# A change to a kernel

A Trainium2 kernel in raw Bass. Each change is traced through the code before it is run; then its result is given, and at the end why.

## The inputs

From the reference program:

~~~python
kernel_name = 'mk_decoder_preln_d2_seqx_r8_a91ad9'
~~~

The reference program's inputs, by name, type and shape:

~~~text
x: float32 [4, 256, 256]
itok_BxS_13_99985: int32 [4, 256]
ctx_2048: float32 [4, 256, 256]
L0_attn_Wq: float32 [256, 256]
L0_attn_bq: float32 [256]
L0_attn_Wk: float32 [64, 256]
L0_attn_bk: float32 [64]
L0_attn_Wv: float32 [64, 256]
L0_attn_bv: float32 [64]
L0_attn_Wo: float32 [256, 256]
L0_attn_bo: float32 [256]
L0_ffn_gate_w: float32 [8, 256]
L0_ffn_w1: float32 [8, 256, 352]
L0_ffn_w2: float32 [8, 176, 256]
L0_ffn_sw1: float32 [176, 256]
L0_ffn_sw2: float32 [176, 256]
L0_ffn_sw3: float32 [256, 176]
L1_attn_in_proj_w: float32 [2112, 256]
L1_attn_conv1d_weight: float32 [1536, 1, 4]
L1_attn_conv1d_bias: float32 [1536]
L1_attn_z_bias: float32 [512]
L1_attn_D: float32 [64]
L1_attn_out_proj_w: float32 [256, 512]
L1_ffn_gate_weight: float32 [8, 256]
L1_ffn_gate_up_weights: float32 [8, 352, 256]
L1_ffn_down_weights: float32 [8, 256, 176]
L1_ffn_shared_gate_up: float32 [704, 256]
L1_ffn_shared_down: float32 [256, 352]
~~~

## The kernel

This version passes the check below. Parts that the changes do not touch are left out, as marked.

~~~python
from contextlib import ExitStack
import numpy as np
import concourse.bass as bass
from concourse import mybir
ALU = mybir.AluOpType
ACT = mybir.ActivationFunctionType
AX = mybir.AxisListType
F32 = mybir.dt.float32
F32R = mybir.dt.float32r
BF16 = mybir.dt.bfloat16
I32 = mybir.dt.int32
U32 = mybir.dt.uint32
P = 128
B, L, D = 4, 256, 256
TOK = B * L
NT = L // P
KD = D // P
EPS = 1e-5
NH, HD = 16, 16
NKV = 4
QSCALE = HD ** -0.5
NEG = -1e30
SLOTS = 6
KQ = SLOTS * HD
VW = 32
VOCAB, E0 = 12500, 4
DVE_EXPERTS = 3
PER_EXPERT = VOCAB // E0
NE, FE = 8, 176
HALF = TOK // 2
TH = HALF // P
ROUTED = NE * FE // P
SHARED = {"C": 2, "F": 3}
EARLY = KD * (384 + D) + E0 * KD * D + E0 * TOK // 2
AHEAD = 2
DOWN_LAG = 2
WCOLS = KD * 2 * P + D
DI, NS, NG, NV = 512, 64, 8, 64
PV = DI // NV
CONV = DI + 2 * NG * NS
CT = CONV // P
KS = 4
NB = 12
HG = 4
NHG = NV // HG
LAG = 3
RR = 3 + 3 * HG
RA = HG // 2 * 3 * NHG
def schedule(stages):
    steps = []
    after = {s: stages[i + 1] if i + 1 < len(stages) else None for i, s in enumerate(stages)}
    def norm(s, b):
        if after[s] is not None:
            steps.append(("ln", after[s], b))
    def turn(s, b):
        if s is not None and s != "E":
            steps.append(("lt", s, b))
    for b in range(B):
        steps.append(("ln", stages[0], b))
        turn(stages[0], b)
    late, last_norm = [], []
    if stages[0] == "B":
        steps.append(("tokens", "B", 0))
    for s in stages:
        steps.append(("switch", s, 0))
        nxt = after[s]
        if s in "AE":
            steps.extend(("qkv_mm", s, (0, t)) for t in range(NT))
            steps.extend(("qkv_split", s, (0, t)) for t in range(NT))
            while late:
                turn(*late.pop(0))
            steps.extend(("qkv_mm", s, (1, t)) for t in range(NT))
            steps.append(("stack_t", s, 0))
# ... lines 74 to 127 left out
        elif s in "CF":
            for hf in range(2):
# ... lines 130 to 132 left out
                        steps.extend(("w_split", s, j) for j in range(AHEAD))
                    steps.append(("gate", s, 0))
                for j in range(n + DOWN_LAG):
                    if j == 1:
                        steps.append(("cw_t", s, hf))
                    if j == 3:
                        while late:
                            turn(*late.pop(0))
                    steps.append(("moe", s, (hf, j)))
                    if j == n - 3 and hf == 0:
                        steps.append(("gate", s, 1))
                    if j < n:
                        steps.append(("a_split", s, (hf, j)))
                        if hf * n + j + AHEAD < 2 * n:
                            steps.append(("w_split", s, hf * n + j + AHEAD))
                steps.append(("moe_y", s, hf))
                for b in (2 * hf, 2 * hf + 1):
                    norm(s, b)
                    late.append((nxt, b))
        elif s == "D":
            for i in range(CT // 2):
                steps.append(("din", s, (0, i)))
                if i:
                    steps.append(("th", s, (0, i - 1)))
                    steps.append(("silu", s, (0, i - 1)))
                if i == 1:
                    while late:
                        turn(*late.pop(0))
                    steps.append(("dt_in", s, 0))
                for k in range(1, KS):
                    steps.append(("tap", s, (0, i, k)))
                if i:
                    steps.append((("dt", "acum", "at", "dz", "ddt")[i - 1], s, 0))
            steps.append(("th", s, (0, CT // 2 - 1)))
            steps.append(("silu", s, (0, CT // 2 - 1)))
            for kind in ("zs", "xt", "cb"):
                steps.append((kind, s, 0))
            units = B * NT
            for u in range(units + 1):
                b, c = divmod(u, NT)
                beside = {}
                if u:
                    beside[LAG] = [("y_t", s, u - 1)]
                    beside[LAG + 1] = [("dy_t", s, u - 1)]
                    beside[LAG + 3] = [("dy", s, u - 1)]
                if u < units:
                    beside.setdefault(1, []).append(("state", s, u))
                if u < units and b + 1 < B:
                    for i in range(3):
                        pair = (b + 1, 3 * c + i)
                        beside.setdefault(3 * i, []).append(("din", s, pair))
                        for k in range(1, KS):
                            beside.setdefault(3 * i + k, []).append(("tap", s, (*pair, k)))
                        beside.setdefault(3 * i + 4, []).append(("th", s, pair))
                        beside.setdefault(3 * i + 5, []).append(("silu", s, pair))
                if u + 1 < units:
                    for hg, kind in ((7, "dz"), (9, "at"), (10, "zs"), (12, "xt"), (13, "cb")):
                        beside.setdefault(hg, []).append((kind, s, u + 1))
                for hg in range(NHG if u < units else LAG + 4):
                    if u < units:
                        steps.append(("ssd", s, (u, hg)))
                    elif hg == 0:
                        steps.append(("ssd_end", s, units))
                    steps.extend(beside.get(hg, []))
                if c == 0 and b:
                    if b == B and nxt == "E":
                        last_norm.append(("ln", nxt, b - 1))
                    else:
                        norm(s, b - 1)
                    if b > 1:
                        turn(nxt, b - 2)
            turn(nxt, B - 2)
            late.append((nxt, B - 1))
    return steps
def number(steps):
    at = {r: {} for r in "TVAOGWY"}
    def fill(ring, *key):
        at[ring][key] = len(at[ring])
    for kind, s, i in steps:
        if kind in ("lt", "m_t", "gate", "cw_t", "dt_in", "at", "dy_t"):
            fill("T", kind, s, i)
        if kind == "dz":
            fill("V", kind, s, i)
        if kind == "acum":
            for k in range(2):
                fill("T", kind, s, k)
        if kind == "qkv_mm" and s == "A":
            fill("V", kind, s, *i)
# ... lines 221 to 240 left out
            fill("G", kind, s, *i)
            if i[1] >= SHARED[s]:
                fill("W", kind, s, *i)
        if kind == "b_y":
            fill("Y", s, i)
        if kind == "moe_y":
            for b in (2 * i, 2 * i + 1):
                fill("Y", s, b)
        if kind == "din":
            fill("A", kind, s, *i)
        if kind == "xt":
            fill("A", kind, s, i, 0)
            if i % 2 == 0:
                fill("A", kind, s, i, 1)
        if kind == "cb":
            for par in range(2):
                fill("V", kind, s, i, par)
        if kind == "ssd":
            fill("A", kind, s, *i)
# ... lines 260 to 269 left out
def decoder(nc, A, out, stages="ABCDEF"):
    steps = schedule(stages)
    at = number(steps)
    with ExitStack() as ctx:
        def sb(name, shape, dt=F32):
            return ctx.enter_context(nc.sbuf_tensor("s_" + name, shape, dt))
        def ps(name):
            return ctx.enter_context(nc.psum_tensor(name, [P, 512], F32))
        def sem(name):
            return ctx.enter_context(nc.semaphore(name))
        bank = [ps(f"bank{i}") for i in range(8)]
        V = bank[0:2]
        AR = [bank[2], bank[3], bank[6]]
        O = bank[4:6]
        T = bank[7]
        G = bank[0:4]
        CW = bank[4]
        Y = bank[5:7]
# ... lines 288 to 308 left out
        NW = 3
# ... lines 310 to 328 left out
        ARENA = 27200
        with ExitStack() as lent:
            arena = lent.enter_context(nc.sbuf_tensor("s_arena", [P, ARENA], F32))
        NA, NS_ = 4, 4
        moe_words = 4 * HALF + 2 * NA * HALF + 2 * NS_ * WCOLS
        BEFORE = ARENA - 2 * KD * TOK - moe_words
        sb("before", [P, BEFORE])
# ... lines 336 to 341 left out
        def cut(words, dt=F32, parts=P):
            a = arena[0:parts, at_[0]:at_[0] + words]
            at_[0] += words
            assert at_[0] <= ARENA, at_
            return a if dt is F32 else a.bitcast(dt)
        QT = cut(2 * NH * L // 2, BF16).rearrange("p (c h q) -> p c h q", c=2, h=NH)
        KT = cut(2 * NH * L // 2, BF16).rearrange("p (c h q) -> p c h q", c=2, h=NH)
# ... lines 349 to 354 left out
        MT = cut(L // 2, BF16, 2 * NH)
        NPT = 4
        PT = cut(NPT * 512).rearrange("p (c n) -> p c n", c=NPT)
# ... lines 358 to 370 left out
        NRAW = 2
        raw = cut(NRAW * 2 * (KS - 1 + L)).rearrange("p (c i t) -> p c i t", c=NRAW, i=2)
        xs = cut(2 * CT * L).rearrange("p (c i t) -> p c i t", c=2, i=CT)
        zt = cut(DI)
        zs = cut(2 * DI).rearrange("p (c n) -> p c n", c=2)
        NU = B * NT
        ddt = cut(NU * NV)
        dec = cut(NU * NV)
        ap_ = cut(3 * NU * NV // 2, BF16).rearrange("p (u j m g) -> p u j m g", u=NU, j=HG, m=3)
        AT = cut(2 * P // 2, BF16, RA).rearrange("p (i s) -> p i s", i=2)
        nAT = cut(2 * P // 2, BF16, RA).rearrange("p (i s) -> p i s", i=2)
        RS, RZ = NHG * HG * P // 2, NHG * P // 2
# ... lines 383 to 386 left out
        XS = NHG * P
# ... lines 388 to 392 left out
        XD = cut(DI)
        Du = cut(2 * DI).rearrange("p (c n) -> p c n", c=2)
        CBs = cut(2 * NG * P).rearrange("p (c g s) -> p c g s", c=2, g=NG)
        NM = 4
        M = cut(NM * 512).rearrange("p (c n) -> p c n", c=NM)
# ... lines 398 to 403 left out
        def sems(names):
            return [sem(n) for n in names.split()]
        x_in, const_in, attn_in, ctx_in, tok_in, gate_in, mix_in, hot_in = sems(
            "x_in const_in attn_in ctx_in tok_in gate_in mix_in hot_in")
# ... lines 408 to 411 left out
        t_full, t_read, v_full, v_read, a_full, a_read, o_read = sems(
            "t_full t_read v_full v_read a_full a_read o_read")
# ... lines 414 to 421 left out
        raw_cleared, conv_done, tanh_ready, xs_ready = sems("raw_cleared conv_done tanh_ready xs_ready")
        z_tanh, halved = sems("z_tanh halved")
        zs_ready, nab_ready, u_ready, w_ready, ln_ready, dt_ready = sems(
            "zs_ready nab_ready u_ready w_ready ln_ready dt_ready")
        ap_ready, decin_ready, dec_ready, rows_landed = sems("ap_ready decin_ready dec_ready rows_landed")
        xsp_ready = sem("xsp_ready")
        du_ready, xd_ready, m_ready, m_used, yf_ready = sems("du_ready xd_ready m_ready m_used yf_ready")
        first = {s: i for i, s in enumerate(stages)}
        turned = [s for s in stages if s != "E"]
        attns = [s for s in stages if s in "AE"]
        def ln_index(s, b):
            return first[s] * B + b
        def attn_index(s, b):
            return attns.index(s) * B + b
        def xn_of(s, b):
            if s == "E":
                k = sum(t < s for t in turned) % 2
                return xnT[:, k].rearrange("p k t -> p (k t)").rearrange("p (n d) -> p n d", d=D)[:, NT * b:NT * b + NT, :]
            return xn[:, ln_index(s, b) % 2]
        def xnT_of(s):
            return xnT[:, turned.index(s) % 2]
        def added(s, b):
            if s in "AE":
                return attn_added, attn_index(s, b) + 1
            if s in "BCF":
                return y_read, at["Y"][s, b] + 1
            return v_read, at["V"]["dy", s, NT * b + 1] + 1
        def previous(s):
            return added(stages[first[s] - 1], B - 1)
        out_v = out.rearrange("b (t p) d -> p (b t) d", p=P)
        x_v = A["x"].rearrange("b (t p) d -> p (b t) d", p=P)
        ctx_v = A["ctx"].rearrange("b (t p) d -> p (b t) d", p=P)
        def row(name, n):
            return A[name].rearrange("(a n) -> a n", a=1).to_broadcast([P, n])
        block = ctx.enter_context(nc.Block())
        def g_other(s):
            return sum(k[0] == "b_h" for k in at["G"])
        def moe_half(s, hf):
            return 2 * (s == "F" and "C" in first) + hf
        def stage_of(ring, key):
            return key[0] if ring == "Y" else key[1]
        def w_all(s):
            return 2 * (SHARED[s] + ROUTED)
        def stack_end(k, t):
            s = attns[k // B]
            return at["A"]["stack_t", s, k % B, t, 2 if s == "A" else 3]
        @block.sync
        def _(sp):
# ... lines 470 to 482 left out
            sp.dma_start(sel[:, :, :], A["sel"]).then_inc(gate_in, 16)
            sp.dma_start(win[:, :, :], A["win"]).then_inc(mix_in, 16)
            sp.dma_start(wout[:, :, :], A["wout"]).then_inc(mix_in, 16)
            sp.dma_start(convw[:, :, :], A["convw"]).then_inc(mix_in, 16)
            sp.dma_start(zb[:, :], row("zb", DI)).then_inc(mix_in, 16)
            sp.dma_start(dskip[:, :], row("dskip", NV)).then_inc(mix_in, 16)
            sp.dma_start(tri[:, :, :], A["tri"]).then_inc(mix_in, 16)
            for kind, s, i in steps:
                if kind == "m_t":
# ... lines 492 to 527 left out
        def _(pool):
            g = nc.gpsimd
            own = [0]
            def link(ins):
                own[0] += 1
                ins.then_inc(pl, 1)
                pool.wait_ge(pl, own[0])
            link(g.memset(mhalf[:, :], -0.5))
            for kind, s, i in steps:
# ... lines 537 to 547 left out
                elif kind == "qkv_split":
# ... lines 549 to 551 left out
                    for t in (tile,):
                        pool.wait_ge(qk_ready, NT * k + t + 1)
                        if k >= 3:
                            pool.wait_ge(pv_used, 8 * (k - 2))
                        src = qf[:, t, 320:384] if s == "A" else ctxn[:, NT * i + t, :]
                        g.tensor_copy(vaug[:, k % 3, t, 0:nk, 0:HD],
                                      src.rearrange("p (g w) -> p g w", g=nk)).then_inc(v_copied, 1)
                        pool.wait_ge(parts_ready, NT * k + t + 1)
                        st = stk[:, t]
                        g.tensor_copy(st[:, NH:NH + nk, 2:5:2, :],
                                      st[:, NH:NH + nk, 0, :].unsqueeze(2).to_broadcast([P, nk, 2, HD]))
                        g.tensor_copy(st[:, NH:NH + nk, 1, :], st[:, NH:NH + nk, 5, :]).then_inc(stack_ready, 1)
                elif kind == "lt" and s in "CF":
                    pool.wait_ge(t_read, at["T"]["lt", s, i] + 1)
                    if s == "F" and "C" in first:
                        pool.wait_ge(w_used, w_all("C"))
                    n = B * (s == "F" and "C" in first) + i
                    cols = slice(i * L, (i + 1) * L)
                    link(g.tensor_copy(xh[:, :, cols], xnT_of(s)[:, :, cols]))
                    g.tensor_tensor(xl[:, :, cols], xnT_of(s)[:, :, cols], xh[:, :, cols], ALU.subtract).then_inc(x_split, 1)
                elif kind == "w_split":
                    w = (w_all("C") if s == "F" and "C" in first else 0) + i
                    pool.wait_ge(wh_ready, w + 1)
                    g.tensor_tensor(wl[:, w % NS_, :], wmoe[:, w % NW, :], wh[:, w % NS_, :], ALU.subtract).then_inc(wl_ready, 1)
                elif kind == "b_mask":
                    pool.wait_ge(mask_ready, E0 - 2)
                    pool.wait_ge(t_read, at["T"]["lt", s, 2 * i + 1] + 1)
                    for e in range(DVE_EXPERTS, E0):
                        g.tensor_tensor(xm[:, i, e], xnT_of(s)[:, :, i * HALF:(i + 1) * HALF],
                                        mask[:, e, i * HALF:(i + 1) * HALF].unsqueeze(1).to_broadcast([P, KD, HALF]),
                                        ALU.mult).then_inc(xm_pool, 1)
                elif kind == "b_h":
                    pool.wait_ge(g_read, at["G"]["b_h", s, i, KD - 1] + 1)
                    for e in range(DVE_EXPERTS, E0):
                        g.tensor_tensor(xm[:, i, e], hb[:, :, :],
                                        mask[:, e, i * HALF:(i + 1) * HALF].unsqueeze(1).to_broadcast([P, KD, HALF]),
                                        ALU.mult).then_inc(hm_pool, 1)
                elif kind == "switch" and s == "D":
                    if first[s]:
                        pool.wait_ge(*previous(s))
                    g.memset(raw[:, :, :, 0:KS - 1], 0.0).then_inc(raw_cleared, 1)
                    pool.wait_ge(raw_cleared, 1)
                elif kind == "dt":
                    pool.wait_ge(t_read, at["T"]["dt_in", s, i] + 1)
                    link(g.tensor_scalar(t_max, t_a, 0.0, None, ALU.max))
                    link(g.tensor_tensor(t_abs, t_max, t_max, ALU.add))
                    g.tensor_tensor(t_abs, t_abs, t_a, ALU.subtract).then_inc(nab_ready, 1)
                    pool.wait_ge(u_ready, 1)
                    g.tensor_scalar(t_1u, t_u, 1.0, None, ALU.add).then_inc(w_ready, 1)
                    pool.wait_ge(w_ready, 1)
                    link(g.tensor_scalar(t_rest, t_1u, -1.0, None, ALU.add))
                    g.tensor_tensor(t_u, t_u, t_rest, ALU.subtract).then_inc(w_ready, 1)
                    g.memset(xsp[0], 0.0)
                    link(g.memset(xsp[1], 0.0))
                elif kind == "xt":
                    c = i % 2
                    pool.wait_ge(a_read, at["A"]["xt", s, i, 0] + 1)
                    pool.wait_ge(dt_ready, 2)
                    if i >= 2:
                        pool.wait_ge(yf_ready, i - 1)
                    if i >= 2:
                        pool.wait_ge(m_used, NHG * (i - 1))
                    x5 = Xt[:, c, :].rearrange("p (j g q w) -> p g j q w", j=HG, g=HG, w=PV)
                    for h in range(HG):
                        ins = g.tensor_copy(xsp[c][:, :, h, :, h, :], x5[:, :, :, h, :])
                    ins.then_inc(xsp_ready, 1)
                    g.tensor_tensor(Du[:, c, :].rearrange("p (h w) -> p h w", w=PV),
                                    Xt[:, c, :].rearrange("p (h w) -> p h w", w=PV),
                                    ddt[:, i * NV:(i + 1) * NV].unsqueeze(2).to_broadcast([P, NV, PV]), ALU.mult).then_inc(du_ready, 1)
                    if c == 0:
                        pool.wait_ge(dec_ready, 1)
                        if i:
                            pool.wait_ge(t_full, at["T"]["state", s, i - 2] + 1)
                        g.tensor_tensor(XD.rearrange("p (h w) -> p h w", w=PV),
                                        Xt[:, c, :].rearrange("p (h w) -> p h w", w=PV),
                                        dec[:, i * NV:(i + 1) * NV].unsqueeze(2).to_broadcast([P, NV, PV]), ALU.mult).then_inc(xd_ready, 1)
        @block.scalar
        def _(act):
            a = nc.scalar
            own = [0]
            def link(ins):
                own[0] += 1
                ins.then_inc(ac, 1)
                act.wait_ge(ac, own[0])
            def start(s):
                if first[s] and s != "C":
                    act.wait_ge(*previous(s))
            for kind, s, i in steps:
# ... lines 640 to 684 left out
                elif kind == "b_h":
                    for f in range(KD):
                        n = at["G"]["b_h", s, i, f]
                        act.wait_ge(g_full, n + 1)
                        if n >= 2:
                            act.wait_ge(g_read, n - 1)
                        a.activation(sg[:, n % 2, :], G[2 * (n % 2)][:, :], ACT.Silu).then_inc(s_ready, 1)
                elif kind == "gate":
                    act.wait_ge(t_full, at["T"]["gate", s, i] + 1)
                    h = 2 * (s == "F" and "C" in first) + i
                    if h:
                        act.wait_ge(cwp_ready, h)
                    a.copy(lg[:, :, :], T[:, 0:TH * NE].rearrange("p (t e) -> p t e", t=TH)).then_inc(t_read, 1)
                    act.wait_ge(gsub_ready, h + 1)
                    a.activation(g2[:, :, :], g1[:, :, :], ACT.Exp).then_inc(gexp_ready, 1)
                elif kind == "cw_t":
                    act.wait_ge(t_full, at["T"]["cw_t", s, i] + 1)
                    m = [v for (kk, ss, hh, jj), v in at["W"].items() if (ss, hh) < (s, i)]
                    if m:
                        act.wait_ge(cw_full, max(m) + 1)
                    a.copy(cwT[:, :], T[:, :].bitcast(BF16)[0:3 * NE, 0:HALF]).then_inc(t_read, 1)
                elif kind == "moe" and i[1] < SHARED[s] + ROUTED:
                    n = at["G"]["moe", s, i[0], i[1]]
                    act.wait_ge(g_full, n + 1)
                    if n >= 2:
                        act.wait_ge(g_read, n - 1)
                    a.activation(sg_moe[:, n % 2, :], G[2 * (n % 2)][:, :], ACT.Silu).then_inc(s_ready, 1)
                elif kind == "w_split":
                    w = (w_all("C") if s == "F" and "C" in first else 0) + i
                    act.wait_ge(w_in[w % NW], 16 * (w // NW + 1))
                    if w >= NS_:
                        act.wait_ge(w_used, w - NS_ + 1)
                    a.copy(wh[:, w % NS_, :], wmoe[:, w % NW, :]).then_inc(wh_ready, 1)
                elif kind == "a_split":
                    hf, j = i
# ... lines 720 to 722 left out
                        act.wait_ge(g_read, n + 1)
                    else:
                        act.wait_ge(cw_read, at["W"]["moe", s, hf, j] + 1)
                    if w >= NA:
                        act.wait_ge(w_used, w - NA + 1)
                    a.copy(ah[:, w % NA, :], act_[:, w % 2, :]).then_inc(ah_ready, 1)
                elif kind == "din":
                    b, j = i
                    m = b * (CT // 2) + j
                    n = at["A"]["din", s, b, j]
                    act.wait_ge(a_full, n + 1)
                    if m >= NRAW:
                        act.wait_ge(xs_ready, m - NRAW + 1)
                    act.wait_ge(halved, 1)
                    if b >= 2:
                        act.wait_ge(v_read, at["V"]["state", s, NT * (b - 2) + 1, 1] + 1)
                    pair = AR[n % 3][:, :].rearrange("p (i t) -> p i t", i=2)
                    for h in range(2):
                        ct = 2 * j + h
                        a.activation(xs[:, b % 2, ct, :], pair[:, h, :], ACT.Identity,
                                     bias=convw[:, ct, KS:KS + 1], scale=convw[:, ct, KS - 1:KS])
                    a.copy(raw[:, m % NRAW, :, KS - 1:], pair).then_inc(a_read, 1)
                elif kind == "th":
                    b, j = i
                    m = b * (CT // 2) + j
                    act.wait_ge(conv_done, (KS - 1) * (m + 1))
                    a.activation(raw[:, m % NRAW, :, KS - 1:], xs[:, b % 2, 2 * j:2 * j + 2, :], ACT.Tanh
                                 ).then_inc(tanh_ready, 1)
                elif kind == "dt_in":
                    act.wait_ge(t_full, at["T"]["dt_in", s, i] + 1)
                    a.copy(t_a, T[:, :]).then_inc(t_read, 1)
                elif kind == "zs":
                    act.wait_ge(v_read, at["V"]["dz", s, i] + 1)
                    if i >= 2:
                        act.wait_ge(yf_ready, i - 1)
                    a.activation(zs[:, i % 2, :], zt[:, :], ACT.Tanh).then_inc(z_tanh, 1)
                elif kind == "dt":
                    act.wait_ge(nab_ready, 1)
                    a.activation(t_u, t_abs, ACT.Exp, scale=-1.0).then_inc(u_ready, 1)
                    act.wait_ge(w_ready, 1)
                    a.activation(t_abs, t_1u, ACT.Ln).then_inc(ln_ready, 1)
                    act.wait_ge(ln_ready, 1)
                    act.wait_ge(w_ready, 2)
                    a.activation(t_1u, t_abs, ACT.Exp, scale=-1.0).then_inc(ln_ready, 1)
                elif kind == "acum":
                    for k, t in ((0, t_a), (1, t_u)):
                        act.wait_ge(t_full, at["T"]["acum", s, k] + 1)
                        a.copy(t, T[:, :]).then_inc(t_read, 1)
                    act.wait_ge(decin_ready, 1)
                    a.activation(dec, dec, ACT.Exp).then_inc(dec_ready, 1)
                elif kind == "at":
                    act.wait_ge(t_full, at["T"]["at", s, i] + 1)
                    if i:
                        act.wait_ge(rows_landed, 16 * 6 * i)
                    src = T[:, :].bitcast(BF16)[0:RA, 0:2 * P].rearrange("p (i s) -> p i s", i=2)
                    a.copy(AT[:, :, :], src)
                    a.activation(nAT[:, :, :], src, ACT.Copy, scale=-1.0).then_inc(t_read, 1)
                elif kind == "xt":
                    n = at["A"]["xt", s, i, 0]
                    act.wait_ge(a_full, n + 1)
                    if i >= 2:
                        act.wait_ge(xsp_ready, i - 1)
                        act.wait_ge(du_ready, i - 1)
                        act.wait_ge(xd_ready, (i - 2) // 2 + 1)
                    a.copy(Xt[:, i % 2, :], AR[n % 3][:, :]).then_inc(a_read, 1)
                    if i % 2 == 0:
                        n = at["A"]["xt", s, i, 1]
# ... lines 790 to 817 left out
        def _(pe):
            mm = nc.tensor.matmul
            tr = nc.tensor.transpose
            def t_bank(*key):
                if at["T"][key]:
                    pe.wait_ge(t_read, at["T"][key])
                return T
            def v_bank(*key):
                n = at["V"][key]
                if n >= 2:
                    pe.wait_ge(v_read, n - 1)
                return V[n % 2]
            def a_bank(*key):
                n = at["A"][key]
                if n >= 3:
                    pe.wait_ge(a_read, n - 2)
                return AR[n % 3]
            def o_bank(*key):
                n = at["O"][key]
                if n >= 2:
                    pe.wait_ge(o_read, n - 1)
                return O[n % 2]
# ... lines 840 to 853 left out
            for kind, s, i in steps:
# ... lines 855 to 1047 left out
                elif kind == "moe":
# ... lines 1049 to 1051 left out
                    if j < last:
# ... lines 1053 to 1058 left out
                        if j == 0:
                            pe.wait_ge(x_split, B * (s == "F" and "C" in first) + 2 * hf + 2)
                        pe.wait_ge(wl_ready, w + 1)
                        parts = [(a_, b_, k) for a_, b_ in ((wth, xh), (wth, xl), (wtl, xh)) for k in range(KD)]
                        for half, full in ((0, g_full), (1, u_full)):
                            for p_, (a_, b_, k) in enumerate(parts):
                                ins = mm(G[2 * (n % 2) + half][:, :], a_[:, k, half, :], b_[:, k, toks],
                                         start=(p_ == 0), stop=(p_ == len(parts) - 1))
                            ins.then_inc(full, 1)
                        if j >= SHARED[s]:
                            m = at["W"]["moe", s, hf, j]
                            if m:
                                pe.wait_ge(cw_read, m)
                            if j == SHARED[s]:
                                pe.wait_ge(t_read, at["T"]["cw_t", s, hf] + 1)
                            mm(CW[:, :], sel[:, j - SHARED[s], :], cwT[:, :], start=True, stop=True).then_inc(cw_full, 1)
                    if j >= DOWN_LAG:
# ... lines 1076 to 1082 left out
                                pe.wait_ge(y_read, m)
                        for t in range(TH):
                            for p_, (a_, b_) in enumerate(((ah, wh), (al, wh), (ah, wl))):
                                ins = mm(Y[t // NT][:, (t % NT) * D:(t % NT + 1) * D], a_[:, w % NA, t * P:(t + 1) * P],
                                         b_[:, w % NS_, 2 * KD * P:], start=(j == 0 and t % NT == 0 and p_ == 0),
                                         stop=(j == last - 1 and p_ == 2), skip_group_check=True)
                        ins.then_inc(w_used, 1)
                elif kind == "din":
                    b, j = i
                    bk = a_bank("din", s, b, j)
                    pe.wait_ge(t_read, at["T"]["lt", s, b] + 1)
                    for h in range(2):
                        ct = 2 * j + h
                        for k in range(KD):
                            ins = mm(bk[:, h * L:(h + 1) * L], win[:, k, ct * P:(ct + 1) * P],
                                     xnT_of(s)[:, k, b * L:(b + 1) * L], start=(k == 0), stop=(k == KD - 1))
                    ins.then_inc(a_full, 1)
                elif kind == "dz":
                    bk = v_bank("dz", s, i)
                    for k in range(KD):
                        ins = mm(bk[:, :], xnT_of(s)[:, k, i * P:(i + 1) * P], win[:, k, CONV:CONV + DI],
                                 start=(k == 0), stop=(k == KD - 1))
                    ins.then_inc(v_full, 1)
                elif kind == "dt_in":
                    bk = t_bank("dt_in", s, i)
                    pe.wait_ge(t_read, at["T"]["lt", s, B - 1] + 1)
                    for u in range(NU):
                        for k in range(KD):
                            ins = mm(bk[:, u * NV:(u + 1) * NV], xnT_of(s)[:, k, u * P:(u + 1) * P],
                                     win[:, k, CONV + DI:], start=(k == 0), stop=(k == KD - 1))
                    ins.then_inc(t_full, 1)
                elif kind == "acum":
                    pe.wait_ge(dt_ready, 1)
                    for k in range(2):
                        bk = t_bank("acum", s, k)
                        mm(bk[:, :], tri[:, k, :], t_max, start=True, stop=True).then_inc(t_full, 1)
                elif kind == "at":
                    bk = t_bank("at", s, i)
                    pe.wait_ge(ap_ready, 1)
                    for h in range(2):
                        ins = tr(bk[:, :].bitcast(BF16)[0:RA, h * P:(h + 1) * P],
                                 ap_[:, i, 2 * h:2 * h + 2, :, :].rearrange("p j m g -> p (j m g)"), identb[:, :])
                    ins.then_inc(t_full, 1)
                elif kind == "xt":
                    b, c = divmod(i, NT)
                    pe.wait_ge(xs_ready, (CT // 2) * (b + 1))
                    for part in range(2 if c == 0 else 1):
                        bk = a_bank("xt", s, i, part)
                        for k in range(4):
                            ins = tr(bk[:, k * P:(k + 1) * P], xs[:, b % 2, 4 * part + k, c * P:(c + 1) * P], ident[:, :])
                        ins.then_inc(a_full, 1)
                elif kind == "cb":
                    b, c = divmod(i, NT)
# ... lines 1136 to 1193 left out
        def _(dve):
            v = nc.vector
            own = [0]
            def link(ins):
                own[0] += 1
                ins.then_inc(dv, 1)
                dve.wait_ge(dv, own[0])
            dve.wait_ge(x_in, 64)
            for kind, s, i in steps:
# ... lines 1203 to 1375 left out
                        m = at["W"]["moe", s, hf, j]
                        dve.wait_ge(cw_full, m + 1)
                        dve.wait_ge(g_read, n + 1)
                        v.tensor_tensor(act_[:, w % 2, :], act_[:, w % 2, :], CW[:, :], ALU.mult).then_inc(cw_read, 1)
                elif kind == "a_split":
                    hf, j = i
                    w = at["G"]["moe", s, hf, j] - g_other(s)
                    dve.wait_ge(ah_ready, w + 1)
                    v.tensor_tensor(al[:, w % NA, :], act_[:, w % 2, :], ah[:, w % NA, :], ALU.subtract).then_inc(al_ready, 1)
                elif kind == "switch" and s == "D":
                    dve.wait_ge(mix_in, 96)
                    dve.wait_ge(raw_cleared, 1)
                    link(v.tensor_scalar(convw[:, :, :], convw[:, :, :], 0.5, None, ALU.mult))
                    v.tensor_scalar(zb[:, :], zb[:, :], 0.5, None, ALU.mult).then_inc(halved, 1)
                elif kind == "tap":
                    b, j, k = i
                    m = b * (CT // 2) + j
                    if k == 1:
                        dve.wait_ge(a_read, at["A"]["din", s, b, j] + 1)
                    else:
                        dve.wait_ge(conv_done, (KS - 1) * m + k - 1)
                    for h in range(2):
                        ct = 2 * j + h
                        o = xs[:, b % 2, ct, :]
                        ins = v.scalar_tensor_tensor(o, raw[:, m % NRAW, h, KS - 1 - k:KS - 1 - k + L],
                                                     convw[:, ct, KS - 1 - k:KS - k], o, ALU.mult, ALU.add)
                    ins.then_inc(conv_done, 1)
                elif kind == "silu":
                    b, j = i
                    m = b * (CT // 2) + j
                    dve.wait_ge(tanh_ready, m + 1)
                    half = xs[:, b % 2, 2 * j:2 * j + 2, :]
                    v.scalar_tensor_tensor(half, raw[:, m % NRAW, :, KS - 1:], 1.0, half, ALU.add, ALU.mult
                                           ).then_inc(xs_ready, 1)
                elif kind == "dz":
                    n = at["V"]["dz", s, i]
                    dve.wait_ge(v_full, n + 1)
                    v.scalar_tensor_tensor(zt[:, :], V[n % 2][:, :], 0.5, zb[:, :], ALU.mult, ALU.add).then_inc(v_read, 1)
                elif kind == "zs":
                    dve.wait_ge(z_tanh, i + 1)
# ... lines 1416 to 1428 left out
                elif kind == "acum":
                    dve.wait_ge(t_read, at["T"]["acum", s, 1] + 1)
                    cum, last, d3 = (a.rearrange("p (b c h) -> p b c h", c=NT, h=NV) for a in (t_a, t_u, dec))
                    v.tensor_tensor(d3[:, :, 0], last[:, :, 0], cum[:, :, 0], ALU.subtract)
# ... lines 1433 to 1470 left out
                    def quarters(a):
                        return a.rearrange("p (j g f) -> p g j f", j=HG, g=HG)
# ... lines 1473 to 1483 left out
def layouts(inp):
    bf = np.dtype("bfloat16")
    f = {k: np.asarray(v) for k, v in inp.items()}
    def rows(w):
        return np.ascontiguousarray(w.reshape(-1, P, w.shape[1]).transpose(1, 0, 2))
# ... lines 1489 to 1502 left out
    def tiles(gate, up, down, n):
        pad = n * P - gate.shape[1]
        gate, up = (np.pad(w, ((0, 0), (0, pad))).reshape(KD, P, n, P) for w in (gate, up))
        down = np.pad(down, ((0, pad), (0, 0))).reshape(n, P, D)
        gu = np.stack([gate, up], 3).transpose(2, 1, 0, 3, 4).reshape(n, P, 2 * KD * P)
        return np.concatenate([gu, down], 2)
    def cat(w):
        return w.transpose(1, 0, 2).reshape(D, NE * FE)
# ... lines 1511 to 1528 left out
    turn = np.tile(np.cos(theta) + np.sin(theta), (1, 2)).astype(np.float32)
    arrays["rope"] = np.ascontiguousarray(np.concatenate([np.tile(turn * np.float32(QSCALE), (1, NH)), np.tile(turn, (1, NKV))],
                                                         1).reshape(NT, P, -1).transpose(1, 0, 2))
    expert = (np.arange(ROUTED * P) // FE).reshape(ROUTED, P)
    arrays["sel"] = np.tile(expert[None] == np.arange(NE)[:, None, None], (3, 1, 1)).astype(bf)
    arrays["iota"] = np.tile(np.arange(NE, dtype=np.float32), (P, 1))
    arrays["tri"] = np.stack([-(i[:, None] <= i[None, :]).astype(np.float32), -np.ones((P, P), np.float32)], 1)
    arrays["onehot"] = np.tile(np.repeat(np.eye(HG), 3, 0)[:, :, None, None], (1, 1, NHG, P)).astype(bf)
    arrays["ones3"] = np.ones((3, NHG, P)).astype(bf)
    return arrays
def kernel(**inputs):
    import concourse.bacc as bacc
    from concourse.bass_utils import run_bass_kernel_spmd
    nc = bacc.Bacc("TRN2", target_bir_lowering=False, num_devices=1)
    arrays = layouts(inputs)
    args = {n: nc.dram_tensor(f"in_{n}", a.shape, mybir.dt.from_np(a.dtype), kind="ExternalInput").ap()
            for n, a in arrays.items()}
    out = nc.dram_tensor("out_x", (B, L, D), F32, kind="ExternalOutput").ap()
    decoder(nc, args, out)
    r = run_bass_kernel_spmd(nc, [{f"in_{n}": a for n, a in arrays.items()}], core_ids=[0])
    return r.results[0]["out_x"]
~~~

## The check

Each version is built for the chip and then run in the instruction-level simulator with its race detector on. The run must end, and the outputs must be finite and agree with the reference within bounds. A version can fail by a data race, a semaphore race, a deadlock, NaN or inf, wrong values, a read of memory that it has not written, or a refusal by the build. The simulator fills memory that was never written with NaN and refuses most reads of bytes that still belong to an earlier tile.

## Change 1, to the kernel above

~~~diff
--- before.py
+++ after.py
@@ -43,6 +43,9 @@
 NB = 12
 HG = 4
 NHG = NV // HG
+PAIRS = CT // 2
+BESIDE_C = 6
+FIRST_PAIRS = 9
 LAG = 3
 RR = 3 + 3 * HG
 RA = HG // 2 * 3 * NHG
@@ -59,8 +62,17 @@
         steps.append(("ln", stages[0], b))
         turn(stages[0], b)
     late, last_norm = [], []
+    pairs = {}
+    beside_c = BESIDE_C if "D" in stages and stages[stages.index("D") - 1:stages.index("D")] == "C" else 0
     if stages[0] == "B":
         steps.append(("tokens", "B", 0))
+    def din(m):
+        steps.append(("din", "D", divmod(m, PAIRS)))
+    def taps(m):
+        steps.extend(("tap", "D", (*divmod(m, PAIRS), k)) for k in range(1, KS))
+    def silu(m):
+        steps.append(("th", "D", divmod(m, PAIRS)))
+        steps.append(("silu", "D", divmod(m, PAIRS)))
     for s in stages:
         steps.append(("switch", s, 0))
         nxt = after[s]
@@ -139,6 +151,15 @@
                         while late:
                             turn(*late.pop(0))
                     steps.append(("moe", s, (hf, j)))
+                    if nxt == "D" and hf == 0 and j == 4:
+                        steps.append(("d_init", nxt, 0))
+                    if nxt == "D" and hf == 1:
+                        if 0 < j - 4 <= beside_c:
+                            taps(j - 5)
+                        if 0 <= j - 4 < beside_c:
+                            din(j - 4)
+                        if 0 < j - 5 <= beside_c:
+                            silu(j - 6)
                     if j == n - 3 and hf == 0:
                         steps.append(("gate", s, 1))
                     if j < n:
@@ -150,22 +171,26 @@
                     norm(s, b)
                     late.append((nxt, b))
         elif s == "D":
-            for i in range(CT // 2):
-                steps.append(("din", s, (0, i)))
-                if i:
-                    steps.append(("th", s, (0, i - 1)))
-                    steps.append(("silu", s, (0, i - 1)))
-                if i == 1:
-                    while late:
-                        turn(*late.pop(0))
-                    steps.append(("dt_in", s, 0))
-                for k in range(1, KS):
-                    steps.append(("tap", s, (0, i, k)))
-                if i:
-                    steps.append((("dt", "acum", "at", "dz", "ddt")[i - 1], s, 0))
-            steps.append(("th", s, (0, CT // 2 - 1)))
-            steps.append(("silu", s, (0, CT // 2 - 1)))
-            for kind in ("zs", "xt", "cb"):
+            if not beside_c:
+                steps.append(("d_init", s, 0))
+            while late:
+                turn(*late.pop(0))
+            steps.append(("dt_in", s, 0))
+            chain = ["dt", "acum", "at", "ddt"]
+            for m in range(beside_c, FIRST_PAIRS):
+                din(m)
+                if m > beside_c:
+                    silu(m - 1)
+                if m == beside_c:
+                    steps.append(("dz", s, 0))
+                taps(m)
+                if chain:
+                    steps.append((chain.pop(0), s, 0))
+                if m == beside_c + 2 and beside_c:
+                    steps.append(("cb", s, 0))
+            silu(FIRST_PAIRS - 1)
+            steps.extend((kind, s, 0) for kind in chain)
+            for kind in ("zs", "xt") + (() if beside_c else ("cb",)):
                 steps.append((kind, s, 0))
             units = B * NT
             for u in range(units + 1):
@@ -177,14 +202,14 @@
                     beside[LAG + 3] = [("dy", s, u - 1)]
                 if u < units:
                     beside.setdefault(1, []).append(("state", s, u))
-                if u < units and b + 1 < B:
-                    for i in range(3):
-                        pair = (b + 1, 3 * c + i)
-                        beside.setdefault(3 * i, []).append(("din", s, pair))
+                for i in range(3):
+                    pair = divmod(FIRST_PAIRS + 3 * u + i, PAIRS)
+                    if pair[0] < B:
+                        beside.setdefault(3 * i + 2, []).append(("din", s, pair))
                         for k in range(1, KS):
-                            beside.setdefault(3 * i + k, []).append(("tap", s, (*pair, k)))
-                        beside.setdefault(3 * i + 4, []).append(("th", s, pair))
-                        beside.setdefault(3 * i + 5, []).append(("silu", s, pair))
+                            beside.setdefault(3 * i + 2 + k, []).append(("tap", s, (*pair, k)))
+                        beside.setdefault(3 * i + 6, []).append(("th", s, pair))
+                        beside.setdefault(3 * i + 7, []).append(("silu", s, pair))
                 if u + 1 < units:
                     for hg, kind in ((7, "dz"), (9, "at"), (10, "zs"), (12, "xt"), (13, "cb")):
                         beside.setdefault(hg, []).append((kind, s, u + 1))
@@ -208,7 +233,7 @@
     at = {r: {} for r in "TVAOGWY"}
     def fill(ring, *key):
         at[ring][key] = len(at[ring])
-    for kind, s, i in steps:
+    for place, (kind, s, i) in enumerate(steps):
         if kind in ("lt", "m_t", "gate", "cw_t", "dt_in", "at", "dy_t"):
             fill("T", kind, s, i)
         if kind == "dz":
@@ -247,7 +272,7 @@
             for b in (2 * i, 2 * i + 1):
                 fill("Y", s, b)
         if kind == "din":
-            fill("A", kind, s, *i)
+            fill("A" if ("switch", s, 0) in steps[:place] else "T", kind, s, *i)
         if kind == "xt":
             fill("A", kind, s, i, 0)
             if i % 2 == 0:
@@ -429,6 +454,7 @@
         first = {s: i for i, s in enumerate(stages)}
         turned = [s for s in stages if s != "E"]
         attns = [s for s in stages if s in "AE"]
+        beside_c = sum(k[0] == "din" for k in at["T"])
         def ln_index(s, b):
             return first[s] * B + b
         def attn_index(s, b):
@@ -448,6 +474,11 @@
             return v_read, at["V"]["dy", s, NT * b + 1] + 1
         def previous(s):
             return added(stages[first[s] - 1], B - 1)
+        def before_d(engine):
+            if beside_c and first["C"]:
+                engine.wait_ge(*previous("C"))
+            elif first["D"] and not beside_c:
+                engine.wait_ge(*previous("D"))
         out_v = out.rearrange("b (t p) d -> p (b t) d", p=P)
         x_v = A["x"].rearrange("b (t p) d -> p (b t) d", p=P)
         ctx_v = A["ctx"].rearrange("b (t p) d -> p (b t) d", p=P)
@@ -586,11 +617,13 @@
                         g.tensor_tensor(xm[:, i, e], hb[:, :, :],
                                         mask[:, e, i * HALF:(i + 1) * HALF].unsqueeze(1).to_broadcast([P, KD, HALF]),
                                         ALU.mult).then_inc(hm_pool, 1)
+                elif kind == "d_init":
+                    before_d(pool)
+                    g.memset(raw[:, :, :, 0:KS - 1], 0.0).then_inc(raw_cleared, 1)
+                    pool.wait_ge(raw_cleared, 1)
                 elif kind == "switch" and s == "D":
                     if first[s]:
                         pool.wait_ge(*previous(s))
-                    g.memset(raw[:, :, :, 0:KS - 1], 0.0).then_inc(raw_cleared, 1)
-                    pool.wait_ge(raw_cleared, 1)
                 elif kind == "dt":
                     pool.wait_ge(t_read, at["T"]["dt_in", s, i] + 1)
                     link(g.tensor_scalar(t_max, t_a, 0.0, None, ALU.max))
@@ -729,23 +762,32 @@
                 elif kind == "din":
                     b, j = i
                     m = b * (CT // 2) + j
-                    n = at["A"]["din", s, b, j]
-                    act.wait_ge(a_full, n + 1)
+                    if m < beside_c:
+                        act.wait_ge(t_full, at["T"]["din", s, b, j] + 1)
+                        bk, read = T, t_read
+                    else:
+                        n = at["A"]["din", s, b, j]
+                        act.wait_ge(a_full, n + 1)
+                        bk, read = AR[n % 3], a_read
                     if m >= NRAW:
                         act.wait_ge(xs_ready, m - NRAW + 1)
                     act.wait_ge(halved, 1)
                     if b >= 2:
                         act.wait_ge(v_read, at["V"]["state", s, NT * (b - 2) + 1, 1] + 1)
-                    pair = AR[n % 3][:, :].rearrange("p (i t) -> p i t", i=2)
+                    pair = bk[:, :].rearrange("p (i t) -> p i t", i=2)
                     for h in range(2):
                         ct = 2 * j + h
                         a.activation(xs[:, b % 2, ct, :], pair[:, h, :], ACT.Identity,
                                      bias=convw[:, ct, KS:KS + 1], scale=convw[:, ct, KS - 1:KS])
-                    a.copy(raw[:, m % NRAW, :, KS - 1:], pair).then_inc(a_read, 1)
+                    a.copy(raw[:, m % NRAW, :, KS - 1:], pair).then_inc(read, 1)
                 elif kind == "th":
                     b, j = i
                     m = b * (CT // 2) + j
                     act.wait_ge(conv_done, (KS - 1) * (m + 1))
+                    if m < beside_c:
+                        half = xs[:, b % 2, 2 * j:2 * j + 2, :]
+                        a.activation(half, half, ACT.Silu, scale=2.0).then_inc(xs_ready, 1)
+                        continue
                     a.activation(raw[:, m % NRAW, :, KS - 1:], xs[:, b % 2, 2 * j:2 * j + 2, :], ACT.Tanh
                                  ).then_inc(tanh_ready, 1)
                 elif kind == "dt_in":
@@ -1089,14 +1131,18 @@
                         ins.then_inc(w_used, 1)
                 elif kind == "din":
                     b, j = i
-                    bk = a_bank("din", s, b, j)
+                    if PAIRS * b + j < beside_c:
+                        pe.wait_ge(mix_in, 96)
+                        bk, full = t_bank("din", s, b, j), t_full
+                    else:
+                        bk, full = a_bank("din", s, b, j), a_full
                     pe.wait_ge(t_read, at["T"]["lt", s, b] + 1)
                     for h in range(2):
                         ct = 2 * j + h
                         for k in range(KD):
                             ins = mm(bk[:, h * L:(h + 1) * L], win[:, k, ct * P:(ct + 1) * P],
                                      xnT_of(s)[:, k, b * L:(b + 1) * L], start=(k == 0), stop=(k == KD - 1))
-                    ins.then_inc(a_full, 1)
+                    ins.then_inc(full, 1)
                 elif kind == "dz":
                     bk = v_bank("dz", s, i)
                     for k in range(KD):
@@ -1382,7 +1428,8 @@
                     w = at["G"]["moe", s, hf, j] - g_other(s)
                     dve.wait_ge(ah_ready, w + 1)
                     v.tensor_tensor(al[:, w % NA, :], act_[:, w % 2, :], ah[:, w % NA, :], ALU.subtract).then_inc(al_ready, 1)
-                elif kind == "switch" and s == "D":
+                elif kind == "d_init":
+                    before_d(dve)
                     dve.wait_ge(mix_in, 96)
                     dve.wait_ge(raw_cleared, 1)
                     link(v.tensor_scalar(convw[:, :, :], convw[:, :, :], 0.5, None, ALU.mult))
@@ -1391,7 +1438,10 @@
                     b, j, k = i
                     m = b * (CT // 2) + j
                     if k == 1:
-                        dve.wait_ge(a_read, at["A"]["din", s, b, j] + 1)
+                        if m < beside_c:
+                            dve.wait_ge(t_read, at["T"]["din", s, b, j] + 1)
+                        else:
+                            dve.wait_ge(a_read, at["A"]["din", s, b, j] + 1)
                     else:
                         dve.wait_ge(conv_done, (KS - 1) * m + k - 1)
                     for h in range(2):
@@ -1403,7 +1453,9 @@
                 elif kind == "silu":
                     b, j = i
                     m = b * (CT // 2) + j
-                    dve.wait_ge(tanh_ready, m + 1)
+                    if m < beside_c:
+                        continue
+                    dve.wait_ge(tanh_ready, m - beside_c + 1)
                     half = xs[:, b % 2, 2 * j:2 * j + 2, :]
                     v.scalar_tensor_tensor(half, raw[:, m % NRAW, :, KS - 1:], 1.0, half, ALU.add, ALU.mult
                                            ).then_inc(xs_ready, 1)
~~~

### Trace

1. Hunks, in the diff's order.
   - Constants: `PAIRS = 6` (CT = 1536/128 = 12), `BESIDE_C = 6`, `FIRST_PAIRS = 9`.
   - `schedule`: computes `beside_c` and adds the helpers `din`, `taps` and `silu`.
   - C's moe loop: adds `d_init` at half 0, and din/taps/silu steps at half 1.
   - D's prologue: reordered; pairs from `beside_c` to 8 come before the units.
   - D's units: pair `9 + 3u + i`, offset by two head groups.
   - `number`: a din before D's switch takes ring T (bank 7) instead of ring A.
   - `decoder`: `beside_c` is counted from T keys; `before_d` is added.
   - Pool: the `raw` memset moves to `d_init`.
   - ACT din: early pairs read T and increment `t_read`. ACT th: early pairs do Silu in place on `xs` and increment `xs_ready`.
   - PE din: bank T with `t_full`, plus a `mix_in` wait.
   - DVE: halving moves to `d_init`; tap waits on `t_read`; silu is skipped for early pairs and its `tanh_ready` count is rebased.

2. Value of `beside_c`. The stages are "ABCDEF", so `stages[2:3] == "C"` holds and the value is 6. In `number`, six dins precede ("switch","D",0), so `sum(k[0] == "din" for k in at["T"])` is also 6. The two agree.

3. Moe loop trips for C. ROUTED = 8·176/128 = 11 and SHARED is 2, giving n = 13 if n is their sum; the line setting it is left out. `range(n + DOWN_LAG)` then gives j = 0..14. The dins run at j = 4..9 (m = 0..5), taps at j = 5..10 and silu at j = 6..11, so all six pairs fit. Step order within one j is `taps(j - 5)`, `din(j - 4)`, `silu(j - 6)`.

4. Is xnT for D's batch 0 ready? After half 0's `moe_y`, `norm` emits ln for D's batches 0 and 1, and `late` holds their turns. At half 1, j == 3, `turn` emits lt. PE din waits `t_read` for ("lt", D, 0), and j = 4 follows. D is at index 3 of `turned`, slot 1, while C at index 2 uses slot 0. There is no clash.

5. T ring. `t_bank` waits `t_read` up to the key's own number, so the previous reader of bank 7 has finished. ACT's last access to T in a din is `a.copy(raw...).then_inc(read, 1)`. The two activations that read T sit ahead of it on ACT's queue, which the Trainium skill's PSUM page describes as strict FIFO. The next fill waits on that copy's completion.

6. Arena overlap. BEFORE = 27200 − 4096 − 12288 = 10816 words stay clear of the moe buffers. `raw` takes 2·2·259 = 1036 words and `xs` takes 2·12·256 = 6144. The cursor's start for them is in left-out lines, so their offset cannot be set down. `before_d` waits for stage B's last addition on Pool and DVE.

7. `d_init` ordering. Pool clears the first three columns of each `raw` row and increments `raw_cleared`. DVE waits on that and on `mix_in` 96, then raises `halved`, which ACT's din waits for. Six `mix_in` loads are printed, 6·16 = 96. These names are covered.

8. Can ACT's `raw` slot reuse be satisfied in the new order? The wait is `if m >= NRAW: act.wait_ge(xs_ready, m - NRAW + 1)`, with `NRAW = 2`. For early pairs, `xs_ready` is raised by ACT's own `a.activation(half, half, ACT.Silu, scale=2.0).then_inc(xs_ready, 1)` in the th branch. DVE's silu does `continue` when m < 6, so it adds nothing for them.
   ACT's conv steps, by trip:
   - j = 4: din(0), no xs wait.
   - j = 5: din(1), no xs wait. The taps belong to DVE.
   - j = 6: din(2), then th(0) from `silu(0)`.

   At j = 6, din(2) has m = 2 and waits for `xs_ready >= 1`. The first increment is th(0), a later step of the same ACT instruction stream. The count is still 0.

9. Could another increment meet that wait? The printed increments of `xs_ready` are ACT's early th and DVE's silu for m ≥ 6. The latter needs `tanh_ready`, which ACT raises only in th of m ≥ 6, later still. `xs_ready` counts conv pairs and no conv pair finishes earlier. ACT executes its stream in program order, so th(0) cannot move ahead of the blocked wait.

10. Old order for comparison. At i = 1 the steps were din(1), th(0), silu(0); at i = 2 din(2) needed silu(0), already scheduled. The new moe loop runs silu one step further behind: din(m) comes before silu(m − 2), with only two `raw` slots. A middle trip, j = 8, has the same form: din(4) wants 3, supplied by th(2), which follows it. D's new prologue has din(m) then silu(m − 1), so din(8) wants 7, supplied by silu(6) at m = 7. That part closes.

11. What stops behind it. ACT no longer does `s_ready` for the next expert's Silu, `wh_ready` or `ah_ready`. PE and DVE then block in half 1 of C, and `sp` never sees the final output ready.

12. Remaining places. `silu(m)` computes h + h·tanh(h) with h = x/2; the early `Silu` with scale 2 acts on the same halved value, so Silu(x) is equal. The in-place ACT write follows `conv_done >= 3(m + 1)`, so all three taps are complete. The rebased `tanh_ready, m - beside_c + 1` matches six skipped increments. In the units, `9 + 3u + i` reaches 23 at u = 4, and the guard `pair[0] < B` stops the rest. Moving cb ahead of xt touches V, whose lines are partly left out.

13. Weighing. The self-wait on ACT at half 1, j = 6 depends on no timing: its only supplier is a later instruction of the same engine. The arena offset is unseen and could at most add an earlier failure. A hang in stage C is the expected first failure.

Verdict before the run: it deadlocks (chance of passing: 3 in 100).

### Result

The version deadlocked.

~~~text
DeadlockException: Deadlock detected!
simulate(): machine quiescent with 13 timeline(s) still parked — deadlock:
  Core 0: ACT waits for DVE, DVE waits for ACT.
  Core 0: ACT is stuck at I-1176 (EventSemaphore, just before kernel.py:780): xs_ready (Sem160) is 0 and must be >= 1. DVE I-9135 (TensorScalarPtr, kernel.py:1460) would add 1, but comes 84 instructions after I-8999, where DVE is stuck; 23 more instructions would add to it.
  Core 0: DVE is stuck at I-8999 (TensorTensor, kernel.py:1430): ah_ready (Sem113) is 19 and must be >= 20. ACT I-1184 (TensorCopy, kernel.py:761) would add 1, but comes 6 instructions after I-1176, where ACT is stuck; 34 more instructions would add to it.
  Core 0: SP is stuck at I-137 (DMACopy, kernel.p
~~~

## Trying a fix

Step 8 found it: ACT's I-1176 is `din(2)`, wanting `xs_ready` >= 1 before its own `th(0)`; step 11 foresaw DVE's `ah_ready` stall, 19 against 20. The repair must queue `silu(j - 6)` before `din(j - 4)`; two `raw` slots then suffice. Other printed din steps close.

~~~diff
--- before.py
+++ after.py
@@ -157,8 +157,8 @@
                         if 0 < j - 4 <= beside_c:
                             taps(j - 5)
+                        if 0 < j - 5 <= beside_c:
+                            silu(j - 6)
                         if 0 <= j - 4 < beside_c:
                             din(j - 4)
-                        if 0 < j - 5 <= beside_c:
-                            silu(j - 6)
                     if j == n - 3 and hf == 0:
                         steps.append(("gate", s, 1))
~~~

At j = 6, `th(0)` needs `conv_done` >= 3, which DVE's taps supply from j = 5, and its increment then admits `din(2)`; later trips repeat this. No count or ring number changes. The remaining risk lies in what the hang hid: the arena offsets of `raw` and `xs`, the earlier `cb`, and the shifted pairs in the units, partly in left-out lines. A pass is likelier than not. Chance of passing: 85 in 100.

The patched version passed the check.

The run confirms that `silu(j - 6)` ahead of `din(j - 4)` cures the fault in the simulator; the patched version was not run on a chip. The swap adds no order beyond the `xs_ready` wait that `din` already had, and gives up no part of the change. The try's "must" is too strong: for early pairs the wait could instead count `conv_done`, since their Silu leaves `raw` alone; no run tested that.

## Why change 1 failed

The rule comes from the code and the message: an engine cannot pass a wait when every increment that could meet it comes behind that wait, in its own stream or in another that depends on it. The message names DVE's I-9135, the `silu` of a pair with m >= 6, as one that would add to `xs_ready`; that step needs `tanh_ready`, which ACT raises only after its early `th` steps, so it lies behind the same wait. Before the change, DVE supplied `xs_ready` in its silu step, and the schedule placed th and silu of a pair ahead of the din that reused its `raw` slot. The Trainium skill's hang page lists unsatisfiable semaphore waits as a cause of hangs, so a chip would hang too (not run).

The trace in hindsight. The verdict was right, and step 8 decided it; steps 9 and 10 hold as well, the one excluding other suppliers and the other showing the original order.

Step 3 could only assume n = 13, since the line that sets it is left out; the message's `ah_ready` target of 20 fits it (13 + 6 + 1). Step 6's arena offset and step 12's `cb` rested on left-out lines. In the deadlocked run the `din` and `tap` steps of the first two early pairs were issued, and the message as printed reports no race. The patched version ran to the end and passed, so neither doubt hid a second fault in the simulator.

To carry over. When a change moves a semaphore's increment onto the engine that also waits on it, or reorders a software pipeline over few slots, check for each kind of waiting trip, from the first on, that the increments it needs can come before it: one on the waiting engine must stand earlier in that engine's own stream, and one on another engine must not depend on anything behind the wait.
